# A change to a kernel

A Trainium2 kernel in raw Bass. Each change is traced through the code before it is run; then its result is given, and at the end why.

## The inputs

The reference program's inputs, by name, type and shape:

~~~text
x: float32 [6250, 32]
src: int32 [106250]
dst: int32 [106250]
edge_attr_3: float32 [106250, 3]
L0_gnn_g: float32 [32, 192]
L0_gnn_mu: float32 [6, 3]
L0_gnn_sigma: float32 [6, 3]
L0_gnn_root: float32 [32, 32]
L0_gnn_bias: float32 [32]
L1_gnn_W1_l: float32 [32, 64]
L1_gnn_b1: float32 [64]
L1_gnn_W1_r: float32 [32, 64]
L1_gnn_W2_l: float32 [64, 32]
L1_gnn_b2: float32 [32]
L1_gnn_W2_r: float32 [64, 32]
L2_gnn_stn1_w: float32 [125, 1, 64]
L2_gnn_stn1_b: float32 [64]
L2_gnn_stn2_w: float32 [125, 64, 64]
L2_gnn_stn2_b: float32 [64]
L2_gnn_stn3_w: float32 [64, 64]
L2_gnn_stn3_b: float32 [64]
L2_gnn_stn4_w: float32 [64, 3]
L2_gnn_stn4_b: float32 [3]
L2_gnn_conv_w: float32 [125, 32, 32]
L2_gnn_conv_b: float32 [32]
L3_gnn_W_l_in: float32 [64, 32]
L3_gnn_b_l_in: float32 [64]
L3_gnn_W_r_in: float32 [64, 32]
L3_gnn_W_l_out: float32 [32, 64]
L3_gnn_b_l_out: float32 [32]
L3_gnn_W_r_out: float32 [32, 64]
~~~

## The kernel

This version passes the check below. Parts that the changes do not touch are left out, as marked.

~~~python
from contextlib import ExitStack
import numpy as np
import concourse.bass as bass
from concourse import mybir
F32 = mybir.dt.float32
I32 = mybir.dt.int32
I16 = mybir.dt.int16
BF16 = mybir.dt.bfloat16
F16 = mybir.dt.float16
ALU = mybir.AluOpType
ACT = mybir.ActivationFunctionType
AX = mybir.AxisListType
ENG = mybir.EngineType
ds = bass.ds
P = 128
N = 6250
E = 106250
C = 32
NB = -(-N // P)
NP = NB * P
# ... lines 21 to 28 left out
G = 4
R = 4
STEP = G * R
TILES_N = -(-((E + NB * (P - 1)) // P) // STEP) * STEP
# ... lines 33 to 39 stand in the diff
NTD = -(-((E + (RUN - 1) * NB * NB + NB * (P - RUN)) // P + 1) // (UBD * G))
assert NTD * UBD * G <= TILES_D
DSETS = TILES_D * QUADS // P
SSETS = -(-(((E + (RUN - 1) * NB * NB) // RUN + NB * (P - 1)) // P + 1) // 16) * 16
RUNW = 112
# ... lines 45 to 49 left out
AW = C + 1
PER_BANK = 512 // AW
ABANKS = -(-NB // PER_BANK)
PER_BANK2 = 512 // (2 * AW)
ABANKS2 = -(-NB // PER_BANK2)
# ... lines 55 to 57 left out
KS, KD = 5, 3
KW = KS ** KD
KG = 6
XW = KG * C
# ... lines 62 to 64 left out
DREC = XW + META
SRC, LOC, ATT, NEWP, FRAC, ROWR, ROWC, DW = 0, 1, 2, 5, 8, 11, 12, 13
GN = 16
CHUNK = 7 * P
NCH = NP // CHUNK
HALF = CHUNK // 2
def build(nc, A, out, debug=None):
    ctx = ExitStack()
    with ctx:
        uniq = [0]
        def sb_in(c, name, shape, dt=F32):
            uniq[0] += 1
            return c.enter_context(nc.sbuf_tensor(f"{name}_{uniq[0]}", shape, dt))
        phase_sems = []
        def sem_in(c, name):
            uniq[0] += 1
            phase_sems.append(nc.alloc_semaphore(f"{name}_{uniq[0]}"))
            return phase_sems[-1]
# ... lines 83 to 86 left out
        def dram(name, shape, dt=F32):
            return nc.dram_tensor(name, shape, dt).ap()
        ps = ctx.enter_context(nc.psum_tensor("ps", [P, 8, 512], F32))
        rec_d = dram("rec_d", (P * TILES_D, DREC))
        rec_r = dram("rec_r", (P * TILES_N, RW))
        map_dram = {k: dram(f"map_{k}", (MAPLEN,), I32) for k in ("d", "da", "r", "ra", "s", "c1", "c2")}
        QW = C + 1 + 4
# ... lines 94 to 100 stand in the diff
        cell2 = dram("cell2", (P * TC, F2 + 4))
        msg1 = dram("msg1", (P * TILES_N, F1 + 1))
        msg2 = dram("msg2", (P * TILES_N, F2 + 1))
        iota_f = sb_in(ctx, "iota_f", [P, P])
        ident = sb_in(ctx, "ident", [P, P])
        ident_b = sb_in(ctx, "ident_b", [P, P], BF16)
        before = sb_in(ctx, "before", [P, P])
# ... lines 108 to 112 left out
        to_run = sb_in(ctx, "to_run", [P, SSETS], I32)
# ... lines 114 to 297 left out
            def then(ins):
                at[0] += 1
                ins.then_inc(sem, 1)
                v.wait_ge(sem, at[0])
# ... lines 302 to 408 left out
                def _(pool):
                    nc.gpsimd.iota(iota_i[:, :], [[1, P]], 0, 0).then_inc(s_io, 1)
                    nc.gpsimd.iota(lane_i[:, :], [[0, 1]], 0, 1).then_inc(s_io, 1)
                    nc.gpsimd.iota(tau_i[:, :], [[1, MQ]], 0, MQ).then_inc(s_io, 1)
                @block.tensor
                def _(pe):
                    sort_pe(pe, srt["r"], 50)
                    sort_pe(pe, srt["c1"], CELLS)
# ... lines 417 to 483 left out
                def _(act):
                    scatter_feed(act, rings, rec_n[:, :, RROWR], rec_n[:, :, :], 0, True)
                    act.wait_ge(s_var, 1)
                    nc.scalar.activation(std[:, :], var[:, :], ACT.Sqrt).then_inc(s_std, 1)
                    with act.Fori(1, NTURN) as i:
                        scatter_feed(act, rings, rec_n[:, :, RROWR], rec_n[:, :, :], i, False)
                @block.gpsimd
                def _(pool):
                    scatter_pool(pool, rings, rec_r, P * TILES_N)
                @block.sync
                def _(sp):
                    sp.dma_start(g_sb[:, :], A["L0_gnn_g"]).then_inc(s_w, 16)
                    sp.dma_start(root[:, :], A["L0_gnn_root"]).then_inc(s_w, 16)
                    sp.dma_start(b_row[:, :], bcast(A["L0_gnn_bias"].unsqueeze(0), [P, C])).then_inc(s_w, 16)
                    blank_tables(sp, s_filled, ((cell1, pad1[:, :, :].rearrange("p u w -> p (u w)"), TC),
                                                (msg1, zpad[:, 0:2 * (F1 + 1)], TILES_N)))
                    sp.wait_ge(s_w, 48)
                    scatter_done(sp, rings)
# ... lines 502 to 569 left out
        def block_ids(eng, key, t, top, count=G):
            _, ids = nc.values_load_multi_w_load_instructions(
                maps[key][0:1, ds(t, count)], engines=[eng], min_val=0, max_val=top,
                skip_runtime_bounds_check_because="the map's entries are bounded where it is made")
            return ids
        def place_by_runs(row_d):
            COLS = TILES_N
            HC = COLS // 2
            LANES = COLS // MQ
            assert LANES * MQ == COLS and LANES <= P
            with ExitStack() as c:
# ... lines 581 to 593 left out
                with nc.Block() as block:
                    @block.sync
                    def _(sp):
                        sp.dma_start(rec_s[:, :, :].rearrange("p t w -> p (t w)"), rec_r.rearrange("(p t) w -> p (t w)", p=P)).then_inc(s_ld, 16)
                        sp.dma_start(tb_i[:, :], map_dram["r"].rearrange("(p q) -> p q", q=MQ)).then_inc(s_ld, 16)
                        sp.dma_start(map_i[:, :], bcast(map_dram["r"].unsqueeze(0), [CELLS, MAPLEN])).then_inc(s_ld, 16)
                        sort_sp(sp, w, "d", "d")
                        sort_sp(sp, w2, "s", "s")
                        sp.wait_ge(s_ld, 48)
# ... lines 603 to 628 left out
                    def _(v):
# ... lines 630 to 644 left out
                        nc.vector.tensor_copy(totals_t[0:LANES, :, :].rearrange("p (b q) x -> p b (q x)", b=2),
                                              ps[0:LANES, 4:6, :]).then_inc(s_totals, 1)
# ... lines 647 to 653 stand in the diff
                                                          op0=ALU.mult, op1=ALU.add))
                        then(nc.vector.tensor_tensor_scan(out=cum_h[:, :], data0=ones[:, 0:CELLS], data1=hist[:, :], initial=0.0,
                                                          op0=ALU.mult, op1=ALU.add))
                        then(nc.vector.tensor_scalar(corr[:, 0:1], cum[:, CELLS - 1:CELLS], float(RUN), None, ALU.mult))
# ... lines 658 to 683 left out
        def split_planes(then, to, rows, rest, t=None):
# ... lines 685 to 699 left out
        def layer_norm(hT, kept=None, planes=None):
            with ExitStack() as c:
# ... lines 702 to 708 left out
                with nc.Block() as block:
# ... lines 710 to 744 left out
                    def _(pe):
# ... lines 746 to 749 left out
                        with pe.Fori(0, NCH) as ch:
# ... lines 751 to 753 left out
                            for j in range(7):
                                tr = nc.tensor.transpose(ps[0:C, j // 4, (j % 4) * P:(j % 4 + 1) * P], hs[:, j, :], ident[:, :])
                            tr.then_inc(s_tr, 1)
                    @block.sync
                    def _(sp):
                        sp.wait_ge(s_h, 1)
# ... lines 760 to 770 left out
        def rows_keep(v, s, acc):
            v.wait_ge(s["closed"], 1)
            for q in range(ABANKS):
                nb = min(PER_BANK, NB - q * PER_BANK)
                nc.vector.tensor_copy(acc[:, q * PER_BANK:q * PER_BANK + nb, :],
                                      ps[:, q, 0:nb * AW].rearrange("p (b w) -> p b w", w=AW)).then_inc(s["kept"], 1)
        def send_runs(planes):
            W = RUNW
# ... lines 779 to 784 stand in the diff
            out = run_rows.rearrange("(u i) w -> u (i w)", i=RUN)
            with ExitStack() as c:
                loc, hot = sb_in(c, "loc", [P, 2, HU, RUN * P], BF16), sb_in(c, "hot", [P, RING, RUN * P], BF16)
                rec, idx = sb_in(c, "rec", [P, UNROLL, RUN * W // 2]), sb_in(c, "idx", [P, 2, HU], I32)
                s_ld = [sem_in(c, f"loaded{u}") for u in range(2)]
                sent = [sem_in(c, f"sent{u}") for u in range(2)]
                s_hot, s_pick, s_fill, s_idx = (sem_in(c, n) for n in ("hot", "picked", "filled", "indexed"))
                with nc.Block() as block:
                    @block.sync
                    def _(sp):
                        with sp.Fori(0, TURNS) as i:
                            for u in range(2):
                                sp.wait_ge(s_hot, i * UNROLL + (u + 1) * HU)
                                sp.dma_start(loc[:, u, :, :].rearrange("p b e -> p (b e)"),
                                             bcast(loc_s[ds((i * UNROLL + u * HU) * RUN * P, HU * RUN * P)].unsqueeze(0),
                                                   [P, HU * RUN * P])).then_inc(s_ld[u], 16)
# ... lines 801 to 812 left out
                    def _(pe):
                        nc.tensor.sem_inc(s_pick, RING)
                        nc.tensor.sem_inc(s_fill, RING)
                        with pe.Fori(0, TURNS) as i:
                            for m in range(UNROLL):
                                k = i * UNROLL + m
                                if m % HU == 0:
                                    ids = block_ids(ENG.PE, "s", i * UNROLL + m, NB - 1, HU)
# ... lines 821 to 827 stand in the diff
                    def _(act):
                        def body(i, first):
                            for m in range(UNROLL):
                                k, u = i * UNROLL + m, m // HU
                                if m % HU == 0:
                                    if not first:
# ... lines 834 to 840 stand in the diff
                        last_row = nc.gpsimd.to_reg(DSETS * P - 1)
                        with pool.Fori(0, TURNS) as i:
                            for m in range(UNROLL):
                                u = m // HU
                                if m % HU == 0:
                                    pool.wait_ge(s_idx, 2 * i + u + 1)
                                    nc.gpsimd.sem_inc(tick, 1)
                                if m % 2 == 0:
                                    pool.wait_ge(s_fill, i * UNROLL + m + 2 + RING)
                                    nc.gpsimd.sem_inc(tick, 1)
                                nc.gpsimd.indirect_dma_start(
                                    out=out, out_offset=bass.IndirectOffsetOnAxis(ap=idx[:, u, m % HU:m % HU + 1], axis=0),
                                    in_=rec[:, m, :], in_offset=None,
                                    bounds_check=last_row, oob_is_err=False).then_inc(sent[u], 16)
                        for u in range(2):
                            pool.wait_ge(sent[u], 16 * HU * TURNS)
# ... lines 857 to 863 stand in the diff
                part = [got[:, n, :, :].bitcast(BF16) for n in range(R)]
                s_got = [sem_in(c, f"got{n}") for n in range(R)]
                s_hot, s_sum, s_closed, s_zero, s_kept = (sem_in(c, n) for n in ("hot", "summed", "closed", "zeroed", "kept"))
                if planes is not None:
                    flat = planes[:, :, :].rearrange("p b w -> p (b w)")
                    loc, node_hot = sb_in(c, "loc", [P, R, G * P], BF16), sb_in(c, "node_hot", [P, R, G * P], BF16)
                    both = sb_in(c, "both", [P, R, G, 2, KD])
# ... lines 871 to 877 stand in the diff
                    @block.sync
                    def _(sp):
                        with sp.Fori(0, NID) as i:
                            for n in range(R):
                                k, t = i * R + n, i * STEP + n * G
                                if planes is not None:
                                    sp.wait_ge(s_node, k + 1)
                                    sp.dma_start(loc[:, n, :], bcast(loc_d[ds(t * P, G * P)].unsqueeze(0), [P, G * P])).then_inc(s_loc[n], 16)
                                    sp.wait_ge(s_there, k + 1)
                                sp.wait_ge(s_sum, k + 1)
                                sp.dma_start(got[:, n, :, :], view[:, ds(t, G), :]).then_inc(s_got[n], 16)
                    @block.tensor
                    def _(pe):
                        def pick(i, n, ids):
                            k = i * R + n
# ... lines 893 to 914 stand in the diff
                        through_zeros(True)
                        nc.tensor.sem_inc(s_sum, R)
                        if planes is not None:
                            nc.tensor.sem_inc(s_pick, R)
                            pick(0, 0, block_ids(ENG.PE, "d", 0, NB - 1))
                        with pe.Fori(0, NID - 1) as i:
                            turn(i, False)
                        turn(NID - 1, True)
                        pe.wait_ge(s_sum, NID * R + R)
                        through_zeros(False).then_inc(s_closed, 1)
                    @block.vector
                    def _(v):
                        def node(i, n):
                            k = i * R + n
                            v.wait_ge(s_loc[n], 16 * (i + 1))
                            v.wait_ge(s_pick, k + 1)
                            nc.vector.tensor_scalar(node_hot[:, n, :], loc[:, n, :], lane_c[:, 0:1], None, ALU.is_equal).then_inc(s_node, 1)
                        def hot(i, n):
                            v.wait_ge(s_sum, i * R + n + 1)
                            one_hot(oh[:, n, :, :], rd, i * STEP + n * G, LOC).then_inc(s_hot, 1)
                        def coordinates(i, n):
# ... lines 936 to 938 left out
                            nc.vector.tensor_reduce(both[:, n, :, 1, :],
                                                    part[n][:, :, 3 * AW:3 * AW + 12].rearrange("p g (q f) -> p g f q", q=3)[:, :, 0:KD, :],
# ... lines 941 to 947 stand in the diff
                                here, there = (both[:, :, :, q, :].rearrange("p r g f -> p (r g) f") for q in range(2))
# ... lines 949 to 969 left out
                        hot(0, 0)
                        with v.Fori(0, NID - 1) as i:
# ... lines 972 to 982 stand in the diff
                for b in range(DSETS):
                    nc.gpsimd.indirect_dma_start(
                        out=run_ids, out_offset=bass.IndirectOffsetOnAxis(ap=idx[:, b:b + 1], axis=0),
                        in_=pay[:, b, :], in_offset=None, bounds_check=last_row, oob_is_err=False).then_inc(sent, 16)
                eng.wait_ge(sent, 16 * DSETS)
            return dict(pool=pool, act=lambda eng: blank_tables(eng, s_blank, blank))
        def source_runs(pay, idx):
            QT = TILES_D // 8
# ... lines 991 to 993 left out
            with ExitStack() as c:
                srcs, by_tile = sb_in(c, "srcs", [P, TILES_D]), h1[:, 0:8 * P].rearrange("p (q x) -> p q x", q=8)
                runs, runs_i = sb_in(c, "runs", [P, DSETS, RUN]), sb_in(c, "runs_i", [P, DSETS, RUN], I32)
                block_i, block_f = sb_in(c, "block_i", [P, DSETS], I32), sb_in(c, "block_f", [P, DSETS])
                loc, none = sb_in(c, "loc", [P, DSETS, RUN]), sb_in(c, "none", [P, DSETS, RUN])
                number, number_f = sb_in(c, "number", [P, DSETS], I32), sb_in(c, "number_f", [P, DSETS])
                map_i, of_tile = (h1[0:CELLS, MAPLEN * n:MAPLEN * n + TILES_D] for n in (1, 2))
                map_i = map_i.bitcast(I32)
# ... lines 1002 to 1008 stand in the diff
                OFF = 3 * 512
                with nc.Block() as block:
                    @block.sync
                    def _(sp):
                        sp.dma_start(map_i, bcast(map_dram["d"][0:TILES_D].unsqueeze(0), [CELLS, TILES_D])).then_inc(s_ld, 16)
                        sp.wait_ge(s_kept, 1)
                        sp.dma_start(src_d.rearrange("(q p l) -> p q l", q=8, l=P), by_tile[0:QT, :, :]).then_inc(s_io, 16)
                        sp.wait_ge(s_io, 16)
                        sp.dma_start(runs[:, :, :], src_d.rearrange("(b p i) -> p b i", p=P, i=RUN)).then_inc(s_io, 16)
                        sp.wait_ge(s_empty, 2)
                        sp.dma_start(run_ids.rearrange("(p b) w -> p (b w)", p=P), empty[:, :, :].rearrange("p b w -> p (b w)")).then_inc(s_far, 16)
                        sp.wait_ge(s_loc_kept, 1)
                        sp.dma_start(loc_d.rearrange("(q p l) -> p q l", q=8, l=P), loc_tile[0:QT, :, :]).then_inc(s_locs_out, 16)
                        sp.wait_ge(s_io, 32)
# ... lines 1023 to 1026 left out
                    def _(pool):
                        nc.gpsimd.iota(number[:, :], [[P, DSETS]], 0, 1).then_inc(s_num, 1)
                    @block.tensor
                    def _(pe):
# ... lines 1031 to 1035 left out
                        for q in range(8):
                            tr = nc.tensor.transpose(ps[0:QT, 6 + q // 4, (q % 4) * P:(q % 4 + 1) * P], locs[:, q * QT:(q + 1) * QT], ident[:, :])
# ... lines 1038 to 1049 left out
                    def _(act):
                        act.wait_ge(s_tile, 1)
                        for ch, (b0, nb) in enumerate(chunks):
                            if ch >= 2:
                                act.wait_ge(s_shift, ch - 1)
                            nc.scalar.copy(quads[:, ch % 2, 0:nb * RUN, :],
                                           bcast(of_tile[:, b0 * RUN:(b0 + nb) * RUN].unsqueeze(2), [CELLS, nb * RUN, QUADS])).then_inc(s_quads, 1)
                    @block.vector
                    def _(v):
                        then = chain(v, k)
# ... lines 1060 to 1066 stand in the diff
                        nc.vector.sem_inc(s_tile, 1)
                        v.wait_ge(s_turned, 1)
                        nc.vector.tensor_copy(by_tile[0:QT, :, :].rearrange("p (b q) x -> p b (q x)", b=2), ps[0:QT, 0:2, :]).then_inc(s_kept, 1)
                        v.wait_ge(s_loc_turned, 1)
                        nc.vector.tensor_copy(loc_tile[0:QT, :, :].rearrange("p (b q) x -> p b (q x)", b=2), ps[0:QT, 6:8, :]).then_inc(s_loc_kept, 1)
                        v.wait_ge(s_io, 32)
                        then(nc.vector.tensor_copy(runs_i[:, :, :], runs[:, :, :]))
                        then(nc.vector.tensor_scalar(block_i[:, :], runs_i[:, :, 0], 7, None, ALU.arith_shift_right))
                        then(nc.vector.tensor_copy(block_f[:, :], block_i[:, :]))
                        then(nc.vector.tensor_scalar(runs_i[:, :, :], runs_i[:, :, :], P - 1, None, ALU.bitwise_and))
# ... lines 1077 to 1085 stand in the diff
                            then(nc.vector.tensor_tensor(some, bcast(iota_f[:, 0:CELLS].unsqueeze(1), [P, nb, CELLS]),
                                                         bcast(block_f[:, B].unsqueeze(2), [P, nb, CELLS]), ALU.is_equal))
# ... lines 1088 to 1093 left out
                        then(nc.vector.tensor_tensor(shift[:, :], shift[:, :], number_f[:, :], ALU.add))
                        then(nc.vector.scalar_tensor_tensor(out=shift[:, :], in0=none[:, :, 0], scalar=FAR, in1=shift[:, :],
# ... lines 1096 to 1133 stand in the diff
        def split(t):
            return t.rearrange("p (h n) -> p h n", h=2)
        def product(bank, rows, terms, sem=None):
# ... lines 1137 to 1139 left out
            if sem is not None:
# ... lines 1141 to 1145 left out
        def turn(bank, y, rows, sem):
            for j in range(7):
                tr = nc.tensor.transpose(ps[:, bank, j * rows:(j + 1) * rows], y[0:rows, j * P:(j + 1) * P], ident[0:rows, 0:rows])
            tr.then_inc(sem, 1)
        def turned(bank, rows):
            return ps[:, bank, 0:7 * rows].rearrange("p (b f) -> p b f", f=rows)
        def add_to_x(ch, bank):
            to = x_nm[:, ds(ch * 7, 7), :]
# ... lines 1154 to 1156 left out
        def post_hidden(acc, h_nm, mean, wl, wr, b_in, vl, vr, b_out, planes, t_nm=None):
            H = 64
# ... lines 1159 to 1170 left out
                    def _(sp):
                        sp.dma_start(w[0:C, :], wl).then_inc(s_w, 16)
                        sp.dma_start(w[C:2 * C, :], wr).then_inc(s_w, 16)
                        sp.dma_start(v_lr[:, 0:C], vl).then_inc(s_w, 16)
                        sp.dma_start(v_lr[:, C:2 * C], vr).then_inc(s_w, 16)
                        sp.dma_start(b1[:, :], column(b_in)).then_inc(s_w, 16)
                        sp.dma_start(b2[:, :], bcast(b_out.unsqueeze(0), [P, C])).then_inc(s_w, 16)
                        sp.wait_ge(s_w, 16 * NW)
# ... lines 1179 to 1246 left out
        def post_rows(acc, mean, bias=None):
# ... lines 1248 to 1252 left out
                    def _(sp):
                        if bias is not None:
                            sp.dma_start(b_row[:, :], bcast(bias.unsqueeze(0), [P, C])).then_inc(s_b, 16)
                            sp.wait_ge(s_b, 16)
# ... lines 1257 to 1277 left out
        def job_post_spline(c, acc, count_row, w1, b1, nodes, lent):
            H = 64
# ... lines 1280 to 1312 left out
                def then(ins):
                    at[0] += 1
                    ins.then_inc(k, 1)
                    v.wait_ge(k, 4 * ch + at[0])
# ... lines 1317 to 1323 left out
        def post_stn(rows, b1, w_in, b_in, w_out, b_out, nodes):
            H = 64
# ... lines 1326 to 1334 left out
                    def _(sp):
                        sp.wait_ge(s_z, 2)
                        for to, what in ((bt[:, :], column(b1)), (w3[:, :], w_in), (b3[:, :], column(b_in)), (w4[:, 0:KD], w_out),
                                         (b4[:, 0:KD], bcast(b_out.unsqueeze(0), [P, KD]))):
                            sp.dma_start(to, what).then_inc(s_w, 16)
                        sp.wait_ge(s_w, 80)
# ... lines 1341 to 1361 left out
                    def _(act):
                        for e in range(2 * NCH):
                            act.wait_ge(s_low, e + 1)
                            nc.scalar.activation(low[:, :], low[:, :], ACT.Exp).then_inc(s_exp, 1)
# ... lines 1366 to 1384 left out
        def source_order_pass(acc, w1, b1, nodes, row_d):
            RING = 5
# ... lines 1387 to 1657 left out
        def destination_order_pass(rd, acc, nodes, F, cells, load_weights):
            W = F + 4
            RING = UBD
# ... lines 1661 to 1817 left out
        def sum_out_rows(msgs, acc):
            W = AW
            RING = 10
            UNROLL = 2 * RING
# ... lines 1822 to 1825 left out
            with ExitStack() as c:
# ... lines 1827 to 1830 left out
                s_hot = sem_in(c, "hot")
                s_got = [sem_in(c, f"got{n}") for n in range(RING)]
                def upper(n, g, q0, q1):
                    words = part[:, n, g, q0:q1, :].rearrange("p q w -> p (q w)").bitcast(BF16)
                    return words.rearrange("p (m h) -> p m h", h=2)[:, :, 1]
# ... lines 1836 to 1842 left out
                with nc.Block() as block:
                    @block.sync
                    def _(sp):
                        with sp.Fori(0, TURNS) as i:
                            for m in range(UNROLL):
                                k, n = i * UNROLL + m, m % RING
                                sp.wait_ge(s_sum, k + 1)
                                sp.dma_start(got[:, n, :, :].rearrange("p g w -> p (g w)"), view[:, ds(k * G * W, G * W)]).then_inc(s_got[n], 16)
                    @block.scalar
                    def _(act):
                        with act.Fori(0, TURNS) as i:
                            for m in range(UNROLL):
                                k, n = i * UNROLL + m, m % RING
                                act.wait_ge(s_got[n], 16 * (2 * i + m // RING + 1))
                                nc.scalar.copy(part[:, n, :, 0, :], got[:, n, :, :]).then_inc(s_msg, 1)
                    @block.gpsimd
                    def _(pool):
                        with pool.Fori(0, TURNS) as i:
                            for m in range(UNROLL):
                                k, n = i * UNROLL + m, m % RING
                                pool.wait_ge(s_msg, k + 1)
                                nc.gpsimd.sem_inc(tick, 1)
                                nc.gpsimd.tensor_tensor(part[:, n, :, 1, :], part[:, n, :, 0, :], all_upper(n, 0), ALU.subtract).then_inc(s_rem, 1)
                    @block.tensor
                    def _(pe):
# ... lines 1868 to 1870 left out
                        with pe.Fori(0, TURNS) as i:
                            for m in range(UNROLL):
                                k, n = i * UNROLL + m, m % RING
                                if m % R == 0:
                                    at = block_ids(ENG.PE, "ra", k * G, ABANKS2 * 512 - 2 * W, STEP)
                                pe.wait_ge(s_rest, k + 1)
# ... lines 1877 to 1884 stand in the diff
                    @block.vector
                    def _(v):
                        nc.vector.memset(zero[:, :], 0.0).then_inc(s_zero, 1)
                        with v.Fori(0, TURNS) as i:
                            for m in range(UNROLL):
                                k, n = i * UNROLL + m, m % RING
                                v.wait_ge(s_sum, k + 1)
                                one_hot(oh[:, n, :, :], rl, k * G, 0).then_inc(s_hot, 1)
                                v.wait_ge(s_rem, k + 1)
                                nc.vector.tensor_tensor(part[:, n, :, 2, :], part[:, n, :, 1, :], all_upper(n, 1), ALU.subtract).then_inc(s_rest, 1)
# ... lines 1895 to 1905 stand in the diff
            RING = 10
            UNROLL = 2 * RING
            TURNS = NI * R // UNROLL
            assert TURNS * UNROLL == NI * R and W <= PITCH
            flat = ps[:, 0:ABANKS2, :].rearrange("p b n -> p (b n)")
            view = msgs.rearrange("(p t) w -> p (t w)", p=P)
            with ExitStack() as c:
                got, mid, low = (sb_in(c, n, [P, RING, G, W]) for n in ("got", "mid", "low"))
                oh, zero = sb_in(c, "oh", [P, RING, G, P], BF16), sb_in(c, "zero", [P, 512], BF16)
                s_mid, s_low, s_hot, s_sum, s_closed, s_zero, s_kept = (sem_in(c, n) for n in (
                    "mid", "low", "hot", "summed", "closed", "zeroed", "kept"))
                s_got = [sem_in(c, f"got{n}") for n in range(RING)]
                def upper(t, n):
                    return t[:, n, :, :].rearrange("p g w -> p (g w)").bitcast(BF16).rearrange("p (g w h) -> p g w h", g=G, h=2)[:, :, :, 1]
# ... lines 1920 to 1925 left out
                    def _(sp):
                        with sp.Fori(0, TURNS) as i:
                            for m in range(UNROLL):
                                k, n = i * UNROLL + m, m % RING
                                sp.wait_ge(s_sum, k + 1)
                                sp.dma_start(got[:, n, :, :].rearrange("p g w -> p (g w)"), view[:, ds(k * G * W, G * W)]).then_inc(s_got[n], 16)
                    @block.scalar
                    def _(act):
                        beside["act"](act)
                    @block.gpsimd
                    def _(pool):
                        beside["pool"](pool)
# ... lines 1938 to 1976 left out
            s["hot"], s["turned"], s["copied"], s["picked"] = (sem_in(c, n) for n in ("hot", "turned", "copied", "picked"))
# ... lines 1978 to 1985 left out
                    tr = nc.tensor.transpose(ps[:, m % 2, g * P:(g + 1) * P], s["oh"][:, m, g, :], ident[:, :])
                tr.then_inc(s["turned"], 1)
            nc.tensor.sem_inc(s["turned"], R)
            nc.tensor.sem_inc(s["copied"], R)
            nc.tensor.sem_inc(s["picked"], R)
# ... lines 1991 to 2019 left out
                    def _(sp):
                        load_weights(sp, s_w)
                        blank_tables(sp, s_blank, blank)
                    @block.vector
                    def _(v):
                        pick_hot(v, s, 0, 0, 0)
                        with v.Fori(0, NID) as i:
                            for n in range(R):
                                pick_hot(v, s, i * R + n + 1, i * STEP + (n + 1) * G, (n + 1) % R)
                    @block.tensor
                    def _(pe):
                        nc.tensor.sem_inc(filled, R)
                        pick_pe(pe, s, nodes, F, pitch, filled)
# ... lines 2033 to 2219 left out
                    def _(sp):
                        sort_sp(sp, w, "c2", "c")
                    @block.scalar
                    def _(act):
                        blank_tables(act, s_blank, blank)
                    @block.tensor
                    def _(pe):
                        sort_pe(pe, w, CELLS)
# ... lines 2228 to 2237 left out
        WMAX = 3 * (25 + 5 + 1)
# ... lines 2239 to 2243 left out
        with ExitStack() as d:
            acc = sb_in(d, "acc", [KW + 1, NP])
# ... lines 2246 to 2249 left out
        with ExitStack() as d:
# ... lines 2251 to 2255 left out
            acc = sb_in(d, "acc", [P, NB, AW])
# ... lines 2257 to 2260 left out
        with ExitStack() as c:
            acc_nm, t_nm = sb_in(c, "acc_nm", [P, NB, AW]), sb_in(c, "t_nm", [P, NB * 4])
            h_nm = sb_in(c, "h_rows", [P, NB, C + 1])
            planes = sb_in(c, "planes", [P, NB, RUNW], BF16)
            layer_norm(None, h_nm, planes)
# ... lines 2266 to 2272 stand in the diff
                blank = ((run_rows, zpad[:, 0:RUNW], TILES_D),)
                with ExitStack() as e:
                    sum_messages(msg1, F1, sums, job_send_ids(pay, idx, sem_in(e, "sent"), blank, sem_in(e, "blanked")))
# ... lines 2276 to 2328 left out
                def _(sp):
                    full = N // P
                    sp.dma_start(out[0:full * P, :].rearrange("(b p) f -> p b f", p=P), x_nm[:, 0:full, :]).then_inc(s_out, 16)
                    sp.dma_start(out[full * P:N, :], x_nm[0:N - full * P, full, :]).then_inc(s_out, 16)
                    sp.wait_ge(s_out, 32)
# ... lines 2334 to 2354 left out
~~~

## The check

Each version is built for the chip and then run in the instruction-level simulator with its race detector on. The run must end, and the outputs must be finite and agree with the reference within bounds. A version can fail by a data race, a semaphore race, a deadlock, NaN or inf, wrong values, a read of memory that it has not written, or a refusal by the build. The simulator fills memory that was never written with NaN and refuses most reads of bytes that still belong to an earlier tile.

## Change 1, to the kernel above

~~~diff
--- before.py
+++ after.py
@@ -33,7 +33,8 @@
 UB = 10
 TURN = UB * G
 NT = TILES_N // TURN
-RUN = 4
+RUN = 8
+PAYW = RUN // 2 + 1
 QUADS = P // RUN
 TILES_D = -(-((E + (RUN - 1) * NB * NB + NB * (P - RUN)) // P + 1) // STEP) * STEP
 UBD = 6
@@ -94,7 +95,7 @@
         run_rows = dram("run_rows", (P * TILES_D, RUNW // 2))
         loc_d = dram("loc_d", (P * TILES_D,), BF16)
         src_d = dram("src_d", (P * TILES_D,))
-        run_ids = dram("run_ids", (P * SSETS, 3))
+        run_ids = dram("run_ids", (P * SSETS, PAYW))
         loc_s = dram("loc_s", (SSETS * RUN * P,), BF16)
         F1, F2 = 64, 32
         cell1 = dram("cell1", (P * TC, F1 + 4))
@@ -647,7 +648,7 @@
                         v.wait_ge(s_hist, 1)
                         then(nc.vector.tensor_copy(hist[:, :], ps[:, 2, 0:CELLS]))
                         then(nc.vector.tensor_scalar(hist_i[:, :], hist[:, :], float(RUN - 1), None, ALU.add))
-                        then(nc.vector.tensor_scalar(hist_i[:, :], hist_i[:, :], 2, None, ALU.arith_shift_right))
+                        then(nc.vector.tensor_scalar(hist_i[:, :], hist_i[:, :], RUN.bit_length() - 1, None, ALU.arith_shift_right))
                         then(nc.vector.tensor_copy(runs[:, :], hist_i[:, :]))
                         nc.vector.sem_inc(s_runs, 1)
                         then(nc.vector.tensor_tensor_scan(out=cum[:, :], data0=ones[:, 0:CELLS], data1=runs[:, :], initial=0.0,
@@ -779,6 +780,7 @@
             RING = 4
             UNROLL = 16
             HU = UNROLL // 2
+            HR = RUN // 2
             TURNS = SSETS // UNROLL
             assert TURNS * UNROLL == SSETS
             flat = planes[:, :, :].rearrange("p b w -> p (b w)")
@@ -821,7 +823,7 @@
                                 pe.wait_ge(s_hot, k + 1 + UNROLL)
                                 pe.wait_ge(s_fill, k + 1)
                                 for g in range(RUN):
-                                    mm = nc.tensor.matmul(ps[:, m % RING, g * W:(g + 1) * W], hot[:, m % RING, g * P:(g + 1) * P],
+                                    mm = nc.tensor.matmul(ps[:, 2 * (m % RING) + g // HR, g % HR * W:(g % HR + 1) * W], hot[:, m % RING, g * P:(g + 1) * P],
                                                           flat[:, ds(ids[m % HU] * W, W)], start=True, stop=True)
                                 mm.then_inc(s_pick, 1)
                     @block.scalar
@@ -834,7 +836,8 @@
                                         act.wait_ge(sent[u], 16 * HU * i)
                                     nc.scalar.copy(idx[:, u, :], to_run[:, ds(i * UNROLL + m, HU)]).then_inc(s_idx, 1)
                                 act.wait_ge(s_pick, k + 1 + RING)
-                                nc.scalar.copy(rec[:, m, :].bitcast(BF16), ps[:, m % RING, 0:RUN * W]).then_inc(s_fill, 1)
+                                nc.scalar.copy(rec[:, m, :].bitcast(BF16).rearrange("p (h w) -> p h w", h=2),
+                                               ps[:, 2 * (m % RING):2 * (m % RING) + 2, 0:HR * W]).then_inc(s_fill, 1)
                         turns(act, TURNS, body)
                     @block.gpsimd
                     def _(pool):
@@ -857,7 +860,13 @@
         def sum_runs(acc, planes=None):
             W = RUNW
             view = run_rows.rearrange("(t p) w -> p t w", p=P)
-            sums = ps[:, 0:ABANKS, :].rearrange("p b n -> p (b n)")
+            wide = planes is not None
+            PITCH = 64
+            banks = -(-NB * PITCH // 512) if wide else ABANKS
+            per = 512 // PITCH if wide else PER_BANK
+            sums = ps[:, 0:banks, :].rearrange("p b n -> p (b n)")
+            picked = [ps[:, 7, q * 64:q * 64 + G * 12] for q in range(2)]
+            assert banks <= 7
             with ExitStack() as c:
                 got, oh = sb_in(c, "got", [P, R, G, W // 2]), sb_in(c, "oh", [P, R, G, P], BF16)
                 zero = sb_in(c, "zero", [P, 512], BF16)
@@ -871,7 +880,7 @@
                     s_loc = [sem_in(c, f"loc{n}") for n in range(R)]
                     s_node, s_pick, s_here, s_there, s_new = (sem_in(c, n) for n in ("node_hot", "picked", "here", "there", "new"))
                 def through_zeros(first):
-                    for q in range(ABANKS):
+                    for q in range(banks):
                         mm = nc.tensor.matmul(ps[:, q, :], zero[:, 0:P], zero[:, :], start=first, stop=not first)
                     return mm
                 with nc.Block() as block:
@@ -893,22 +902,24 @@
                             pe.wait_ge(s_node, k + 1 + R)
                             pe.wait_ge(s_here, k + 1)
                             for g in range(G):
-                                mm = nc.tensor.matmul(ps[:, 6 + n % 2, g * 12:(g + 1) * 12], node_hot[:, n, g * P:(g + 1) * P],
+                                mm = nc.tensor.matmul(picked[n % 2][:, g * 12:(g + 1) * 12], node_hot[:, n, g * P:(g + 1) * P],
                                                       flat[:, ds(ids[g] * W + 3 * AW, 12)], start=True, stop=True)
                             mm.then_inc(s_pick, 1)
                         def turn(i, last):
-                            at = block_ids(ENG.PE, "da", i * STEP, ABANKS * 512 - AW, STEP)
-                            if planes is not None:
-                                ids = block_ids(ENG.PE, "d", i * STEP + G, NB - 1, STEP - G if last else STEP)
+                            if wide:
+                                ids = block_ids(ENG.PE, "d", i * STEP, NB - 1, STEP if last else STEP + G)
+                            else:
+                                at = block_ids(ENG.PE, "da", i * STEP, ABANKS * 512 - AW, STEP)
                             for n in range(R):
                                 k = i * R + n
-                                if planes is not None and not (last and n == R - 1):
-                                    pick(i + (n + 1) // R, (n + 1) % R, ids[n * G:(n + 1) * G])
+                                if wide and not (last and n == R - 1):
+                                    pick(i + (n + 1) // R, (n + 1) % R, ids[(n + 1) * G:(n + 2) * G])
                                 pe.wait_ge(s_got[n], 16 * (i + 1))
                                 pe.wait_ge(s_hot, k + 1)
                                 for g in range(G):
+                                    to = sums[:, ds(ids[n * G + g] * PITCH if wide else at[n * G + g], AW)]
                                     for q in range(3):
-                                        mm = nc.tensor.matmul(sums[:, ds(at[n * G + g], AW)], oh[:, n, g, :], part[n][:, g, q * AW:(q + 1) * AW],
+                                        mm = nc.tensor.matmul(to, oh[:, n, g, :], part[n][:, g, q * AW:(q + 1) * AW],
                                                               start=False, stop=False)
                                 mm.then_inc(s_sum, 1)
                         pe.wait_ge(s_zero, 1)
@@ -941,7 +952,7 @@
                                                     AX.X, ALU.add).then_inc(s_there, 1)
                             v.wait_ge(s_pick, k + 1 + R)
                             nc.vector.tensor_reduce(both[:, n, :, 0, :],
-                                                    ps[:, 6 + n % 2, 0:G * 12].rearrange("p (g q f) -> p g f q", g=G, q=3)[:, :, 0:KD, :],
+                                                    picked[n % 2].rearrange("p (g q f) -> p g f q", g=G, q=3)[:, :, 0:KD, :],
                                                     AX.X, ALU.add).then_inc(s_here, 1)
                             if n == R - 1:
                                 new, att = (rd[:, ds(i * STEP, STEP), w:w + KD] for w in (NEWP, ATT))
@@ -972,11 +983,12 @@
                             turn(i, False)
                         turn(NID - 1, True)
                         v.wait_ge(s_closed, 1)
-                        for q in range(ABANKS):
-                            nb = min(PER_BANK, NB - q * PER_BANK)
-                            nc.vector.tensor_copy(acc[:, q * PER_BANK:q * PER_BANK + nb, :],
-                                                  ps[:, q, 0:nb * AW].rearrange("p (b w) -> p b w", w=AW)).then_inc(s_kept, 1)
-                        v.wait_ge(s_kept, ABANKS)
+                        pitch = PITCH if wide else AW
+                        for q in range(banks):
+                            nb = min(per, NB - q * per)
+                            nc.vector.tensor_copy(acc[:, q * per:q * per + nb, :],
+                                                  ps[:, q, 0:nb * pitch].rearrange("p (b w) -> p b w", w=pitch)[:, :, 0:AW]).then_inc(s_kept, 1)
+                        v.wait_ge(s_kept, banks)
         def job_send_ids(pay, idx, sent, blank, s_blank):
             def pool(eng):
                 last_row = nc.gpsimd.to_reg(P * SSETS - 1)
@@ -1002,7 +1014,7 @@
                 sel, shift = sb_in(c, "sel", [P, CH, CELLS]), sb_in(c, "shift", [P, DSETS])
                 quads = sb_in(c, "quads", [CELLS, 2, CH * RUN, QUADS])
                 locs, loc_tile = sb_in(c, "locs", [P, TILES_D]), sb_in(c, "loc_tile", [P, 8, P], BF16)
-                empty = sb_in(c, "empty", [P, SSETS, 3])
+                empty = sb_in(c, "empty", [P, SSETS, PAYW])
                 k, s_srcs, s_turned, s_kept, s_io, s_ld, s_num, s_tile, s_shift, s_took, s_empty, s_far, s_quads = (sem_in(c, n) for n in (
                     "chain", "srcs", "turned", "kept", "stored", "loaded", "number", "of_tile", "shift", "taken", "emptied", "far", "quads"))
                 s_locs, s_loc_turned, s_loc_kept, s_locs_out = (sem_in(c, n) for n in ("locs", "locs_turned", "locs_kept", "locs_stored"))
@@ -1060,7 +1072,7 @@
                         nc.vector.tensor_copy(srcs[:, :], rd[:, 0:TILES_D, SRC]).then_inc(s_srcs, 1)
                         nc.vector.tensor_copy(locs[:, :], rd[:, 0:TILES_D, LOC]).then_inc(s_locs, 1)
                         then(nc.vector.memset(empty[:, :, :].rearrange("p b w -> p (b w)").bitcast(BF16), 255.0))
-                        nc.vector.memset(empty[:, :, 2].bitcast(I32), 1 << 20).then_inc(s_empty, 2)
+                        nc.vector.memset(empty[:, :, PAYW - 1].bitcast(I32), 1 << 20).then_inc(s_empty, 2)
                         v.wait_ge(s_ld, 16)
                         then(nc.vector.tensor_copy(of_tile, map_i))
                         then(nc.vector.tensor_scalar(of_tile, of_tile, lane_c[0:CELLS, 0:1], None, ALU.is_equal))
@@ -1077,9 +1089,9 @@
                         then(nc.vector.tensor_copy(loc[:, :, :], runs_i[:, :, :]))
                         then(nc.vector.tensor_scalar(none[:, :, :], runs[:, :, :], float(NO_NODE), 128.0, ALU.is_ge, ALU.mult))
                         then(nc.vector.tensor_tensor(pay[:, :, :].rearrange("p b w -> p (b w)").bitcast(BF16).rearrange(
-                            "p (b h) -> p b h", h=6)[:, :, 0:RUN], loc[:, :, :], none[:, :, :], ALU.add))
+                            "p (b h) -> p b h", h=2 * PAYW)[:, :, 0:RUN], loc[:, :, :], none[:, :, :], ALU.add))
                         v.wait_ge(s_num, 1)
-                        then(nc.vector.tensor_copy(pay[:, :, 2].bitcast(I32), number[:, :]))
+                        then(nc.vector.tensor_copy(pay[:, :, PAYW - 1].bitcast(I32), number[:, :]))
                         then(nc.vector.tensor_copy(number_f[:, :], number[:, :]))
                         for ch, (b0, nb) in enumerate(chunks):
                             B, some = slice(b0, b0 + nb), sel[:, 0:nb, :]
@@ -1096,38 +1108,35 @@
                                                             op0=ALU.mult, op1=ALU.add))
                         then(nc.vector.tensor_copy(idx[:, :], shift[:, :]))
         def turn_ids():
-            FULL_Q, LAST_Q = SSETS * RUN // P, SSETS * RUN % P
+            FULL_Q = SSETS * RUN // P
+            assert FULL_Q * P == SSETS * RUN and FULL_Q <= 16
             with ExitStack() as c:
-                back, loc = sb_in(c, "back", [P, SSETS, 3]), sb_in(c, "loc", [P, SSETS * RUN], BF16)
-                by_set = sb_in(c, "by_set", [P, FULL_Q + 1, P], BF16)
+                back, loc = sb_in(c, "back", [P, SSETS, PAYW]), sb_in(c, "loc", [P, SSETS * RUN], BF16)
+                by_set = sb_in(c, "by_set", [P, FULL_Q, P], BF16)
                 turned = ps[:, 0:2, :].rearrange("p b n -> p (b n)").bitcast(BF16)
                 s_io, s_loc, s_turned, s_kept, s_idx = (sem_in(c, n) for n in ("loaded", "loc", "turned", "kept", "to_run"))
                 with nc.Block() as block:
                     @block.sync
                     def _(sp):
                         sp.dma_start(back[:, :, :], run_ids.rearrange("(b p) w -> p b w", p=P)).then_inc(s_io, 16)
-                        sp.wait_ge(s_kept, 2)
-                        sp.dma_start(loc_s[0:FULL_Q * P * P].rearrange("(q r p) -> r q p", r=P, p=P), by_set[:, 0:FULL_Q, :]).then_inc(s_io, 16)
-                        sp.dma_start(loc_s[FULL_Q * P * P:SSETS * RUN * P].rearrange("(r p) -> r p", p=P),
-                                     by_set[0:LAST_Q, FULL_Q, :]).then_inc(s_io, 16)
-                        sp.wait_ge(s_io, 48)
+                        sp.wait_ge(s_kept, 1)
+                        sp.dma_start(loc_s.rearrange("(q r p) -> r q p", r=P, p=P), by_set[:, :, :]).then_inc(s_io, 16)
+                        sp.wait_ge(s_io, 32)
                     @block.vector
                     def _(v):
                         v.wait_ge(s_io, 16)
                         nc.vector.tensor_copy(loc[:, :].rearrange("p (b i) -> p b i", i=RUN),
                                               back[:, :, :].rearrange("p b w -> p (b w)").bitcast(BF16).rearrange(
-                                                  "p (b h) -> p b h", h=6)[:, :, 0:RUN]).then_inc(s_loc, 1)
-                        nc.vector.tensor_copy(to_run[:, :], back[:, :, 2].bitcast(I32)).then_inc(s_idx, 1)
+                                                  "p (b h) -> p b h", h=2 * PAYW)[:, :, 0:RUN]).then_inc(s_loc, 1)
+                        nc.vector.tensor_copy(to_run[:, :], back[:, :, PAYW - 1].bitcast(I32)).then_inc(s_idx, 1)
                         v.wait_ge(s_turned, 1)
-                        nc.vector.tensor_copy(by_set[:, 0:FULL_Q, :].rearrange("p q x -> p (q x)"), turned[:, 0:FULL_Q * P]).then_inc(s_kept, 1)
-                        nc.vector.tensor_copy(by_set[0:LAST_Q, FULL_Q, :], turned[0:LAST_Q, FULL_Q * P:(FULL_Q + 1) * P]).then_inc(s_kept, 1)
+                        nc.vector.tensor_copy(by_set[:, :, :].rearrange("p q x -> p (q x)"), turned[:, 0:FULL_Q * P]).then_inc(s_kept, 1)
                         v.wait_ge(s_idx, 1)
                     @block.tensor
                     def _(pe):
                         pe.wait_ge(s_loc, 1)
-                        for q in range(FULL_Q + 1):
-                            n = P if q < FULL_Q else LAST_Q
-                            tr = nc.tensor.transpose(turned[0:n, q * P:(q + 1) * P], loc[:, q * P:q * P + n], ident_b[:, :])
+                        for q in range(FULL_Q):
+                            tr = nc.tensor.transpose(turned[:, q * P:(q + 1) * P], loc[:, q * P:(q + 1) * P], ident_b[:, :])
                         tr.then_inc(s_turned, 1)
         def halves(bank, rows):
             return ps[0:rows, bank:bank + 2, 0:HALF]
@@ -1877,8 +1886,8 @@
                                 pe.wait_ge(s_hot, k + 1)
                                 for g in range(G):
                                     col = at[m % R * G + g]
-                                    nc.tensor.matmul(flat[:, ds(col, 2 * W)], oh[:, n, g, :], upper(n, g, 0, 2), start=False, stop=False)
-                                    mm = nc.tensor.matmul(flat[:, ds(col + W, W)], oh[:, n, g, :], upper(n, g, 2, 3), start=False, stop=False)
+                                    for q in range(3):
+                                        mm = nc.tensor.matmul(flat[:, ds(col, W)], oh[:, n, g, :], upper(n, g, q, q + 1), start=False, stop=False)
                                 mm.then_inc(s_sum, 1)
                         pe.wait_ge(s_sum, NI * R + RING)
                         through_zeros(False).then_inc(s_closed, 1)
@@ -1895,11 +1904,9 @@
                         v.wait_ge(s_closed, 1)
                         for q in range(ABANKS2):
                             nb = min(PER_BANK2, NB - q * PER_BANK2)
-                            sums = ps[:, q, 0:nb * 2 * W].rearrange("p (b s w) -> p b s w", s=2, w=W)
-                            to = acc[:, q * PER_BANK2:q * PER_BANK2 + nb, :]
-                            nc.vector.tensor_copy(to, sums[:, :, 0, :]).then_inc(s_kept, 1)
-                            v.wait_ge(s_kept, 2 * q + 1)
-                            nc.vector.tensor_tensor(to, to, sums[:, :, 1, :], ALU.add).then_inc(s_kept, 1)
+                            nc.vector.tensor_copy(acc[:, q * PER_BANK2:q * PER_BANK2 + nb, :],
+                                                  ps[:, q, 0:nb * 2 * W].rearrange("p (b w) -> p b w", w=2 * W)[:, :, 0:W]).then_inc(s_kept, 1)
+                        v.wait_ge(s_kept, ABANKS2)
         def sum_messages(msgs, F, acc, beside):
             W = F + 1
             PITCH = 2 * AW
@@ -2266,7 +2273,7 @@
             next_phase()
             with ExitStack() as d:
                 spare = acc_nm[:, :, :].rearrange("p b w -> p (b w)")
-                pay, idx = spare[:, 0:DSETS * 3].rearrange("p (b w) -> p b w", w=3), spare[:, DSETS * 3:DSETS * 4].bitcast(I32)
+                pay, idx = spare[:, 0:DSETS * PAYW].rearrange("p (b w) -> p b w", w=PAYW), spare[:, DSETS * PAYW:DSETS * (PAYW + 1)].bitcast(I32)
                 source_runs(pay, idx)
                 next_phase()
                 sums = sb_in(d, "sums", [P, NB, F1 + 1])
~~~

### Trace

1. Hunks in order.
- Constants: RUN 4→8, new PAYW=5. This moves QUADS, TILES_D, NTD, DSETS, SSETS.
- `run_ids` rows widen from 3 to PAYW.
- place_by_runs: the shift becomes `RUN.bit_length() - 1`.
- send_runs: HR=4; matmul outputs use banks `2 * (m % RING) + g // HR`; the Scalar copy reads two banks.
- sum_runs: PITCH 64, `banks`, `per`, and `picked`, two column ranges of bank 7; `through_zeros` covers `banks`; map "d" replaces "da" when wide; the final copy changes.
- source_runs: `empty` and `pay` use PAYW.
- turn_ids: the partial group is removed; semaphore counts go 48→32 and kept 2→1.
- sum_out_rows: three matmuls into one column range, one copy per bank.
- Caller: `pay` and `idx` views of `spare`.

2. Sizes. NB=49. TILES_D: 106250+7·2401+49·120 = 128937; //128 = 1007; +1 = 1008 = 63·16. NTD = 1008/24 = 42, and 42·24 = 1008 satisfies the assert with equality. DSETS = 1008·16/128 = 126. SSETS: 123057//8 = 15382, plus 6223 = 21605; //128 = 168; +1 = 169; rounded to 176. TURNS = 11 in send_runs, 11·16 = 176. In turn_ids 176·8 = 1408 = 11·128, so FULL_Q=11 and its assert holds.

3. Does anything keyed to 8 tile groups overflow? QT = 126, at most 128 partitions; `src_d` splits as 8·126·128 = 129024 = P·1008. `runs` takes (126, 128, 8), also 129024. `of_tile` takes 126·8 = 1008 columns. MAPLEN is in omitted lines; `by_tile` ends at column 1024 and `map_i` begins at MAPLEN, so a MAPLEN of at least 1024 is implied and 1008 fits. The chunk code at 1088 to 1093 is left out.

4. Payload. `pay` is 126·5 = 630 words and `idx` runs 630:756, inside 49·33 = 1617. As bf16 each record has 10 halves; 0:8 are locations, and 8:10 are word 4 = PAYW-1, the number. Locations cannot exceed 127+128 = 255, so they are exact in bf16. `empty` writes 255.0 everywhere, then word 4 after `then` waits. Both readers in turn_ids use 2·PAYW and PAYW-1, so the new layout is consistent.

5. turn_ids. Transposes q=0..7 fill bank 0 (8·256 B), q=8..10 bank 1; none crosses. The vector copy waits `s_turned` 1 and reads 1408 bf16. SP waits `s_kept` 1, with one increment left; `s_io` reaches 16+16 = 32. Removed increments and removed waits agree. `loc_s` has 11·128·128 elements, all written before the phase ends.

6. place_by_runs. The shift is now 3, and (h+7)>>3 is the ceiling by 8. `corr` uses float(RUN). Lines 658 to 683 are not printed, so nothing is concluded about them.

7. send_runs. m=0: g 0..3 go to bank 0 at columns 0, 112, 224, 336; g 4..7 to bank 1. m=3: banks 6 and 7. m=4 returns to banks 0 and 1 after `pe.wait_ge(s_fill, k + 1)`, where s_fill starts at RING, so copy 0 has completed. The copy of m reads [P,2,448] and `rec[:, m, :]` is 448 fp32 = 896 bf16 = 2·448. Scalar reading banks 0 and 1 runs beside PE writing 2 and 3, which are distinct. `run_rows` has 129024/8 = 16128 rows of runs, equal to DSETS·P; `last_row` fits. SBUF growth here is loc +16 KiB, hot +4 KiB, rec +14 KiB; the total cannot be formed.

8. sum_runs sums. banks = ceil(3136/512) = 7. Block 0 is at 0, block 7 at 448..480, block 48 at 3072..3104 in bank 6. Each 33-column output stays within one bank. `through_zeros(True)` sets the bits of all 512 columns in banks 0..6, so the later start=False matmuls add. The final copy takes 8 blocks for q=0..5 and 1 for q=6, 49 in all; `s_kept` reaches 7.

9. Ids. i=0 loads 20 entries from 0. n=0 picks with ids[4:8], n=3 with ids[16:20], which are the next turn's first four. A middle i=30 starts at 480. i=61 reads 976..995. The last turn loads 16 from 992, picks n=0..2 up to ids[12:16], and skips n=3. `at` is undefined when wide, but the conditional expression does not touch it. Loading 20 values at once is new for PE, while the former 32 live values drop to 20.

10. `picked`. Formerly pick k wrote bank `6 + n % 2`, so successive picks used different banks. Now k=0 writes ps[:, 7, 0:48] and k=1 writes ps[:, 7, 64:112]: disjoint bytes, one bank, all four quadrants. Bits first: each pick is start=True, stop=True with nothing accumulating in bank 7, so clearing bits there is harmless, and the sums lie in banks 0..6.

11. Can PE write bank 7 while Vector reads it? The read of k waits `v.wait_ge(s_pick, k + 1 + R)`, which orders it after pick k only. PE, in its step for tile k, issues pick k+1 before the sum of k, under `pe.wait_ge(s_node, k + 1 + R)` and `pe.wait_ge(s_here, k + 1)`, k being the pick's own number. The first `s_here` increment is in omitted vector lines. The two-slot `n % 2` scheme fits a start of two: pick 2 then waits for read 0, not read 1. With that, after pick 1 completes Vector reads columns 64:112 for k=1, while PE may start pick 2 into columns 0:48 once node_hot 2 is made. A start of one would serialise them, but would leave the second slot without use.

12. Does the node order close it? node k+1 waits only for `s_loc` and `s_pick`, and nothing printed makes it wait for read k. Vector's queue order is in the omitted `turn`. If node k+1 is queued before coordinates k, as lookahead needs, PE and Vector overlap at k=1, at k=100 and near the end. The Trainium skill's PSUM page says two engines on one bank and quadrant at once raise an error even at disjoint columns. Before the change, alternating banks made this overlap legal; no wait was added with the merge.

13. sum_out_rows. Three start=False matmuls of 33 columns add the planes at `col`; the bits are set by the zero pass whose closing form is printed. The final view takes 0:33 of each 66-word pitch. `s_kept` receives one increment per bank and the added wait asks for ABANKS2. The dropped in-place add removes its own wait. PE alone writes there until `s_closed`, so this hunk closes.

14. Weighing. Shapes, payload, counts and bank boundaries close where printed. The fault that stands is the pair in bank 7: PE pick k+1 against Vector's `tensor_reduce` of `picked[n % 2]`, unordered if `s_here` starts at two. It depends on omitted lines, so a pass remains possible. Space growth in send_runs is a smaller risk. The forecast is a PSUM bank conflict reported as a data race in the wide sum_runs.

Verdict before the run: it fails with a data race (chance of passing: 40 in 100).

### Result

The version failed with a data race.

~~~text
PsumBankConflict: PSUM bank conflict (core 0): DVE READ(ps) and the earlier PE WRITE(ps) both use PSUM bank 7, partitions 0-31, and nothing orders them: the earlier instruction is PE instruction #19344 and engine DVE is only synchronized with PE instructions through #19340.
Prior Instruction I-22665 :  PE Matmult out=[dt.float32@ps_set+3684:[[4096, 128], [1, 12]]] in=[dt.bfloat16@planes_334_set:R[PE_tmp_22663][[5488, 128], [1, 12]], dt.bfloat16@node_hot_505_set+896:[[2048, 128], [1, 128]]] start_tensor_calc=True stop_tensor_calc=True tile_size=(128, 128) tile_position=(0, 0)  update:S[picked_512]++1
Current Instruction I-23318 : DVE TensorReduce wait:S[picked_512]>=R[DVE_tmp_23315] out=[dt.float32@both_506_set:[[96, 128], [6, 4], [1, 3]]] in=[dt.float32@ps_set+3584:[[4096, 128], [12, 4], [1, 3], [4, 3]]] op=AluOpType.add axis=AxisListType.X  update:S[here_513]++1
~~~

## Trying a fix

Steps 10 to 12 found it. PE #19344 wrote columns 100 to 111 of bank 7 (offset 3684), the odd slot's g=3; the DVE TensorReduce reads from 3584, the even slot, synchronized only through #19340. Separate banks restore the old schedule without relying on `s_here`'s unseen start.

~~~diff
--- before.py
+++ after.py
@@ -862,10 +862,11 @@
             view = run_rows.rearrange("(t p) w -> p t w", p=P)
             wide = planes is not None
-            PITCH = 64
-            banks = -(-NB * PITCH // 512) if wide else ABANKS
-            per = 512 // PITCH if wide else PER_BANK
+            PITCH = 57
+            per = 9 if wide else PER_BANK
+            banks = -(-NB // per)
             sums = ps[:, 0:banks, :].rearrange("p b n -> p (b n)")
-            picked = [ps[:, 7, q * 64:q * 64 + G * 12] for q in range(2)]
-            assert banks <= 7
+            picked = [ps[:, 6 + q, 0:G * 12] for q in range(2)]
+            assert banks <= 6
+            assert all(b * PITCH % 512 + AW <= 512 and b * PITCH // 512 == b // 9 for b in range(NB))
             with ExitStack() as c:
                 got, oh = sb_in(c, "got", [P, R, G, W // 2]), sb_in(c, "oh", [P, R, G, P], BF16)
@@ -987,6 +988,7 @@
                         for q in range(banks):
                             nb = min(per, NB - q * per)
+                            first = q * per * pitch if wide else q * 512
                             nc.vector.tensor_copy(acc[:, q * per:q * per + nb, :],
-                                                  ps[:, q, 0:nb * pitch].rearrange("p (b w) -> p b w", w=pitch)[:, :, 0:AW]).then_inc(s_kept, 1)
+                                                  sums[:, first:first + nb * pitch].rearrange("p (b w) -> p b w", w=pitch)[:, :, 0:AW]).then_inc(s_kept, 1)
                         v.wait_ge(s_kept, banks)
         def job_send_ids(pay, idx, sent, blank, s_blank):
~~~

At pitch 57, nine blocks advance 513 columns, so bank q's last block ends at most at 456 + 5 + 33 = 494. Block 48 ends at 2769, in bank 5. Sums use six banks, leaving 6 and 7 for alternating picks as before the change. No wait or count rule changes; the closing copies number six. Slices straddle a bank boundary only in columns dropped by the view. A later hidden fault remains the main risk. Chance of passing: 85 in 100.

The patched version passed the check.

The run confirms that sums in banks 0 to 5 and picks alternating between banks 6 and 7 pass the check; it was not run on a chip. This cures the fault, adds no wait, and keeps the overlap and the block ids in place of "da". It gives up the pitch of 64 and the single pick bank. The order that protects reuse of a slot rests on left-out lines and was not tested alone.

## Why change 1 failed

Deciding rule: two engines may not touch one PSUM bank and 32-partition quadrant unordered, even at disjoint columns. The Trainium skill's PSUM page states it, and measured TensorE writes against VectorE reads giving `PSUM_COLLISION` and wrong read data. Whether these two overlap on silicon was not run. Before the change `ps[:, 6 + n % 2, ...]` gave neighbouring picks separate banks, so the two-slot lookahead was legal.

The trace in hindsight. The forecast was right. Steps 10 to 12 decided it. Steps 11 and 12 rested on left-out lines: the start value of `s_here` and the order inside the Vector `turn`. The failing run shows that the overlap is possible. The four-matmul spacing fits pick 0 followed directly by pick 1, since later picks have the sum matmuls between them; on that reading `s_here` starts at two or more. The example in step 11 was read 1 against pick 2, while the run stopped at an even read against an odd pick. The space doubt about send_runs closes for the check, since the patched version leaves that phase alone and passes.

To carry over. When a change packs a double buffer that alternated between two PSUM banks into column ranges of one bank, check that each TensorE write and each VectorE read of the other slot that share a 32-partition quadrant are ordered, whichever comes first, since disjoint columns do not separate them.
